# Splitting the reload of the second-layer feature table into per-part DMAs and moving it against the early block loads on the sync queue

A Trainium2 kernel in raw Bass, reviewed for correctness before it was run.

## The reference

~~~python
import numpy as np
import jax
import jax.numpy as jnp
def _softmax(x, axis=-1):
    return jax.nn.softmax(x, axis=axis)
def _gelu(x):
    return jax.nn.gelu(x, approximate=True)
def _silu(x):
    return jax.nn.silu(x)
def _sigmoid(x):
    return jax.nn.sigmoid(x)
def _layernorm(x, axis=-1, eps=1e-5):
    m = jnp.mean(x, axis=axis, keepdims=True)
    v = jnp.var(x, axis=axis, keepdims=True)
    return (x - m) / jnp.sqrt(v + eps)
def _scatter_add(tgt, idx, src, axis=0):
    return tgt.at[idx].add(src)
def _segment_sum(src, seg, n):
    return jax.ops.segment_sum(src, seg, n)
kernel_name = 'mk_adj_preln_d1_adj_128_6d1711'
def setup_inputs(seed: int = 0):
    np.random.seed(seed)
    _w = jnp.asarray
    def _rec_inputs():
        import jax
        import jax.numpy as jnp
        _gk = jax.random.key(seed)
        x = -9.806e-05 + 1 * jax.random.normal(jax.random.fold_in(_gk, 1), (8192, 128), jnp.float32)
        _w = (1.0 + jnp.arange(8192, dtype=jnp.float32)) ** -0.5
        _w = _w / _w.mean()
        _pij = jnp.clip(0.000488281 * _w[:, None] * _w[None, :], 0.0, 1.0)
        _a = jax.random.uniform(jax.random.fold_in(_gk, 2), (8192, 8192)) < _pij
        _a = jnp.logical_or(_a, jnp.eye(8192, dtype=bool))
        _af = _a.astype(jnp.float32)
        _af = _af * jax.random.uniform(jax.random.fold_in(_gk, 3), (8192, 8192), jnp.float32, 0.05, 1)
        adj = _af
        return x, adj
    x, adj = _rec_inputs()
    def _L0_gnn_setup():
        import jax, jax.numpy as jnp
        import numpy as np
        def _lap_mul(A, x):
            d = 1.0 / jnp.sqrt(jnp.sum(A, axis=-1))
            return d[:, None] * (A @ (d[:, None] * x))
        key = jax.random.key(seed)
        k1, k2, k3, k4, k5, k6 = jax.random.split(key, 6)
        N, D_IN, D_OUT = (4096, 128, 128)
        x = jax.random.normal(k1, (N, D_IN), dtype=jnp.float32)
        A = jax.random.uniform(k2, (N, N), dtype=jnp.float32)
        s1 = 1.0 / np.sqrt(D_IN)
        W1 = jax.random.uniform(k3, (D_IN, D_OUT), minval=-s1, maxval=s1, dtype=jnp.float32)
        b1 = jax.random.uniform(k4, (D_OUT,), minval=-s1, maxval=s1, dtype=jnp.float32)
        W2 = jax.random.uniform(k5, (D_IN, D_OUT), minval=-s1, maxval=s1, dtype=jnp.float32)
        b2 = jax.random.uniform(k6, (D_OUT,), minval=-s1, maxval=s1, dtype=jnp.float32)
        return {'x': x, 'A': A, 'W1': W1, 'b1': b1, 'W2': W2, 'b2': b2, 'sigma': 1, 'k': 4}
    _L0_gnn_all = _L0_gnn_setup()
    _L0_gnn_in = {k: v for k, v in _L0_gnn_all.items() if k in ('W1', 'b1', 'W2', 'b2', )}
    del _L0_gnn_all
    return {
        "x": x,
        "adj": adj,
        "L0_gnn_W1": _L0_gnn_in["W1"],
        "L0_gnn_b1": _L0_gnn_in["b1"],
        "L0_gnn_W2": _L0_gnn_in["W2"],
        "L0_gnn_b2": _L0_gnn_in["b2"],
    }
def reference(x, adj, L0_gnn_W1, L0_gnn_b1, L0_gnn_W2, L0_gnn_b2):
    import jax
    import jax.numpy as jnp
    def _L0_gnn_ref(x, A, W1, b1, W2, b2, sigma, k):
        import jax, jax.numpy as jnp
        import numpy as np
        def _lap_mul(A, x):
            d = 1.0 / jnp.sqrt(jnp.sum(A, axis=-1))
            return d[:, None] * (A @ (d[:, None] * x))
        z = _lap_mul(A, x) @ W1 + b1
        z = jax.nn.leaky_relu(z, negative_slope=0.1)
        sq = jnp.sum(z * z, axis=-1)
        d2 = sq[:, None] + sq[None, :] - 2.0 * (z @ z.T)
        d2 = jnp.maximum(d2, 0.0)
        S = jnp.sqrt(d2 + 1e-10)
        S = jnp.exp(-S / (2.0 * sigma))
        order = jnp.argsort(-S, axis=-1)
        ranks = jnp.argsort(order, axis=-1)
        S = jnp.where(ranks < k, S, 0.0)
        A2 = S + A
        out = _lap_mul(A2, x) @ W2 + b2
        return out
    h = jnp.maximum(_layernorm(x, axis=-1), 0.0)
    x = x + _L0_gnn_ref(h, adj, L0_gnn_W1, L0_gnn_b1, L0_gnn_W2, L0_gnn_b2, 1, 4)
    return x
_drawn_inputs = setup_inputs
def setup_inputs(seed=0):
    import zlib
    import numpy as np
    out = dict(_drawn_inputs(seed))
    spreads = {}
    factors = {}
    for name, (base, spread) in spreads.items():
        noise = np.random.default_rng([zlib.crc32(name.encode()), seed]).standard_normal(out[name].shape)
        drawn = base * np.exp(spread * noise) if base else spread * noise
        out[name] = jnp.asarray(drawn.astype(out[name].dtype))
    for name, factor in factors.items():
        out[name] = (out[name] * factor).astype(out[name].dtype)
    return out
~~~

## The kernel before

This version passed the check below.

Parts that the change does not touch are left out, as marked.

~~~python
from contextlib import ExitStack
import concourse.bass as bass
import concourse.mybir as mybir
import numpy as np
P = 128
N = 8192
D = 128
TILES = N // P
SLAB = 512
SLABS = N // SLAB
QT = SLAB // P
QUADS = TILES // QT
GROUPS = 8
SPG = SLABS // GROUPS
QPG = QUADS // GROUPS
PREPS = 4
PREP_SLABS = PREPS
PREP_TILES = TILES // PREPS
BATCHES = QUADS // PREPS
PREP_FIRST = 2
PARTS = 4
PART_QUADS = QUADS // PARTS
PART_TILES = TILES // PARTS
RING = 4
BLOCK = QT * SLAB
HALVES = 2
HALF = BLOCK // HALVES
HIGHS = 4
TOPK = 4
PADT = 2
CHUNKS = (((4, False, True), (3, True, False), (4, False, True), (3, True, False), (2, False, False)),
          ((3, True, True), (4, False, True), (3, True, False), (4, False, False), (2, True, False)))
NCHUNKS = len(CHUNKS[0])
CLAMPS = 2
assert all(sum(c[0] for c in cs) == SLABS and sum(c[2] for c in cs) == CLAMPS for cs in CHUNKS)
EARLY = PART_TILES + 4
EARLY_SLABS = (TILES - EARLY) // QT
LAST_QUADS = QUADS - PART_QUADS
EPS_LN = 1e-5
EPS_DIST = 1e-10
SLOPE = 0.1
def build(nc, x, at_blocks, w1, b1, w2, b2, out, w_table, hw2_table, partials):
    f32, f32r, bf16, u32 = mybir.dt.float32, mybir.dt.float32r, mybir.dt.bfloat16, mybir.dt.uint32
    ALU = mybir.AluOpType
    ACT = mybir.ActivationFunctionType
    AX = mybir.AxisListType
    ds = bass.ds
    x_tiles = x.rearrange("(t p) d -> p t d", p=P)
    out_tiles = out.rearrange("(t p) d -> p t d", p=P)
    hw2_tiles = hw2_table.rearrange("(t p) d -> p t d", p=P)
    w_tiles = w_table.rearrange("(t p) d -> p t d", p=P)
    def known(g):
# ... lines 53 to 69 left out
    ADDS = QUADS - 1
    GATHERS = QT * TOPK
    CONSTANTS = 12
    ADD_CREDIT = RING
    MULT_CREDIT = RING
    HALF_CREDIT = HALVES * RING
    TURN = 1
    ctx = ExitStack()
    with ctx:
        def sb(name, shape, dt=f32):
            return ctx.enter_context(nc.sbuf_tensor(name, shape, dt))
        def sem(name):
            return ctx.enter_context(nc.semaphore(name))
# ... lines 83 to 108 left out
        row0 = at(r3, "row0", [P, N])
        w_all = at(r3, "w_all", [P, TILES, D])
        r4 = room(4 * N)
        y_hi = at(r4, "y_hi", [P, TILES, D], f32r)
# ... lines 113 to 119 left out
        part_in = at(r4 + 18432, "part_in", [P, SLAB])
        part_late = at(r4 + 20480, "part_late", [P, (SLABS - EARLY_SLABS) * SLAB])
        rows = [row0, row1]
        r5 = room(4 * RING * BLOCK)
# ... lines 124 to 126 left out
        a_hi = at(ra, "a_hi", [P, HIGHS, HALF], f32r)
        w_first = at(ra, "w_first", [P, PART_TILES, D])
        part_out = at(ra + 8192, "part_out", [P, SLAB])
        nsq = sb("nsq", [P, N], bf16)
# ... lines 131 to 170 left out
        psum = ctx.enter_context(nc.psum_tensor("psum", [P, 8 * SLAB], f32))
# ... lines 172 to 198 left out
        hw2_stored = sem("hw2_stored")
        hw2_loaded = sem("hw2_loaded")
        folded = sem("folded")
        rowsum_ps = sem("rowsum_ps")
# ... lines 203 to 248 left out
        oT_made = sem("oT_made")
        oT_ps = sem("oT_ps")
        xs_loaded = sem("xs_loaded")
        mix_step = sem("mix_step")
        outs_made = sem("outs_made")
        out_stored = sem("out_stored")
        waits_passed = sem("waits_passed")
        def wait_alone(eng, signal, value):
            eng.wait_ge(signal, value)
            eng.sem_inc(waits_passed, 1)
        def split2(k):
            return k, 16 * ((READS1 + k) // RING + 1), k % RING, k
        def early(slab, pos):
            return (slab * PART_QUADS + (READS2 + pos),
                    slab * (16 * PART_QUADS // RING) + 16 * ((READS1 + READS2 + pos) // RING + 1), pos % RING)
        def split3(slab, pos):
            return (slab * LAST_QUADS + (READS2 + READS3 + pos),
                    slab * (16 * LAST_QUADS // RING) + 16 * ((READS1 + READS2 + READS3 + pos) // RING + 1),
                    pos % RING, slab * LAST_QUADS + (READS2 + pos))
        def arrived(eng, this):
            eng.wait_ge(block_loaded[this[2]], this[1])
        def arrived1(eng, slab, pos):
            eng.wait_ge(block_loaded[pos % RING], slab * (16 * QUADS // RING) + 16 * (pos // RING + 1))
        def products_done(eng, count):
            eng.wait_ge(halves, count * HALVES + HALF_CREDIT)
        def each_tile(eng, tile):
            with eng.Fori(0, PART_TILES // 2 + 1) as pair:
                for u in range(2):
                    tile(lambda k, c=0, u=u: pair * (2 * k) + (u * k + c), u)
            for t in range(PART_TILES + 2, EARLY):
                tile(lambda k, c=0, t=t: t * k + c, t % 2, single=t)
            with eng.Fori(0, EARLY_SLABS) as slab:
                for q in range(QT):
                    tile(lambda k, c=0, q=q: slab * (QT * k) + ((EARLY + q) * k + c), q % 2, slab=slab, q=q)
        block = ctx.enter_context(nc.Block())
        @block.sync
        def _(sp):
            sp.dma_start(xn[:, 0:PREP_TILES, :], x_tiles[:, 0:PREP_TILES, :]).then_inc(x_loaded, 16)
            sp.dma_start(w12[:, 0, :], w1).then_inc(small_loaded, 16)
            sp.dma_start(w12[:, 1, :], w2).then_inc(small_loaded, 16)
            sp.dma_start(b1c[:, :], b1.rearrange("(p a) -> p a", a=1)).then_inc(small_loaded, 16)
            sp.wait_ge(row0_clear, 1)
            sp.dma_start(b2row[0:1, :], b2.rearrange("(a d) -> a d", a=1)).then_inc(small_loaded, 16)
            def load(slab, q, slot):
                sp.dma_start(ring[:, slot, :], at_blocks[slab, q, :, :]).then_inc(block_loaded[slot], 16)
            for g in range(GROUPS):
                with sp.Fori(SPG * g, SPG * (g + 1)) as slab:
                    for pos in range(QUADS):
                        if pos < RING:
                            wait_alone(sp, added, slab * ADDS + (ADD_CREDIT + pos - 3))
                        else:
                            wait_alone(sp, added, slab * ADDS + (ADD_CREDIT + max(pos - RING, 1)))
                        if g and pos < RING:
                            later, later_before = (known(h) - mults_through(h, pos + QUADS - RING)
                                                   for h in (g, g - 1))
                            wait_alone(sp, multiplied, (slab - SPG * g) * (known(g) - later + later_before)
                                       + (MULT_CREDIT + mults_before(g) - later_before))
                        elif g and order1(g)[pos - RING][1]:
                            wait_alone(sp, multiplied, (slab - SPG * g) * known(g)
                                       + (MULT_CREDIT + mults_before(g) + mults_through(g, pos - RING)))
                        load(slab, order1(g)[pos][0], pos % RING)
            def slot_free(this):
                wait_alone(sp, halves, this[0] * HALVES + (HALF_CREDIT - HALVES * (RING - 1)))
            sp.wait_ge(added, ADD_CREDIT + SLABS * ADDS)
            for k, (slab, q) in enumerate(blocks2):
                if k < RING:
                    sp.wait_ge(multiplied, MULT_CREDIT + MULTS1 - known(GROUPS - 1)
                               + mults_through(GROUPS - 1, k + QUADS - RING))
                else:
                    sp.wait_ge(halves, (k - RING + 1) * HALVES + HALF_CREDIT)
                load(slab, q, k % RING)
            def reload(slab, pos):
                slot_free(split3(slab, pos))
                load(slab, PART_QUADS + pos, pos % RING)
            def load_early(slab):
                for pos in range(PART_QUADS):
                    slot_free(early(slab, pos))
                    load(slab, pos, pos)
            def store_w(part):
                sp.wait_ge(w_made, part + 1)
                t = slice(part * PART_TILES, (part + 1) * PART_TILES)
                sp.dma_start(w_tiles[:, t, :], w_all[:, t, :] if part else w_first[:, :, :]).then_inc(w_stored, 16)
            def load_x(slab):
                sp.dma_start(xs[:, :].rearrange("p (c d) -> p c d", d=D),
                             x_tiles[:, ds(slab * QT, QT), :]).then_inc(xs_loaded, 16)
            def store_out(slab):
                sp.dma_start(out_tiles[:, ds(slab * QT, QT), :],
                             outs[:, :].rearrange("p (c d) -> p c d", d=D)).then_inc(out_stored, 16)
            def load_part(slab):
                sp.dma_start(part_in[:, :], partials[:, ds(slab * SLAB, SLAB)]).then_inc(part_loaded, 16)
            def store_part(slab):
                wait_alone(sp, part_saved, slab + (1 + TURN))
                sp.dma_start(partials[:, ds(slab * SLAB, SLAB)], part_out[:, :]).then_inc(part_stored, 16)
            load_early(0)
            sp.wait_ge(hw2_stored, 16 * PREPS)
            sp.dma_start(w_first[:, :, :], hw2_tiles[:, 0:PART_TILES, :]).then_inc(hw2_loaded, 16)
            store_w(0)
            with sp.Fori(1, EARLY_SLABS + 1) as slab:
                load_early(slab)
                store_part(slab - 1)
            load_early(EARLY_SLABS + 1)
            sp.wait_ge(row_free, 2 + TILES - 1)
            sp.dma_start(w_all[:, PART_TILES:, :], hw2_tiles[:, PART_TILES:, :]).then_inc(hw2_loaded, 16)
            with sp.Fori(EARLY_SLABS + 2, SLABS - 1) as slab:
                load_early(slab)
            for part in range(1, PARTS):
                store_w(part)
            load_early(SLABS - 1)
            for pos in range(LAST_QUADS):
                reload(0, pos)
                if pos == RING:
                    sp.wait_ge(part_saved, SLABS + TURN)
                    sp.dma_start(partials[:, EARLY_SLABS * SLAB:], part_late[:, :]).then_inc(part_stored, 16)
            sp.wait_ge(part_stored, 16 * (EARLY_SLABS + 1 + TURN))
            load_part(0)
            for pos in range(LAST_QUADS):
                reload(1, pos)
                if pos == PART_QUADS:
                    load_x(0)
                if pos == PART_QUADS + 3:
                    sp.wait_ge(oT_ps, 1)
                    load_part(1)
            with sp.Fori(2, SLABS) as slab:
                for pos in range(LAST_QUADS):
                    reload(slab, pos)
                    if pos == PART_QUADS:
                        wait_alone(sp, outs_made, slab - 1)
                        store_out(slab - 2)
                    if pos == PART_QUADS + 2:
                        wait_alone(sp, out_stored, (slab - 1) * 16)
                        load_x(slab - 1)
                    if pos == PART_QUADS + 3:
                        wait_alone(sp, oT_ps, slab)
                        load_part(slab)
            sp.wait_ge(outs_made, SLABS - 1)
            store_out(SLABS - 2)
            sp.wait_ge(out_stored, 16 * (SLABS - 1))
            load_x(SLABS - 1)
            sp.wait_ge(outs_made, SLABS)
            store_out(SLABS - 1)
            sp.wait_ge(w_stored, 16 * PARTS)
            sp.wait_ge(out_stored, 16 * SLABS)
        @block.gpsimd
        def _(pool):
            nc.gpsimd.memset(b2row[:, :], 0.0).then_inc(row0_clear, 1)
            made = [0]
            def constant(ins):
                made[0] += 1
                ins.then_inc(const_made, 1)
                pool.wait_ge(const_made, made[0])
            constant(nc.gpsimd.memset(ident[:, :], 0.0))
            constant(nc.gpsimd.affine_select(out=ident[:, :], in_=ident[:, :], compare_op=ALU.not_equal, fill=1.0,
                                             base=0, pattern=[[-1, P]], channel_multiplier=1))
            constant(nc.gpsimd.memset(ones[:, :], 1.0))
            constant(nc.gpsimd.memset(neg_ones[:, :], -1.0))
            constant(nc.gpsimd.memset(eps_ln[:, :], EPS_LN))
            constant(nc.gpsimd.memset(eps_dist[:, :], EPS_DIST))
            constant(nc.gpsimd.memset(part_rows[:, :], 0.0))
            for r in (0, 32, 64):
                constant(nc.gpsimd.memset(part_rows[r:r + 1, :], 1.0))
            constant(nc.gpsimd.memset(z_hi[:, N:N + PADT * P].bitcast(f32), 0.0))
            constant(nc.gpsimd.memset(z_lo[:, N:N + PADT * P].bitcast(f32), 0.0))
            assert made[0] == CONSTANTS
            with pool.Fori(0, SLABS) as slab:
                wait_alone(pool, y_made, slab + 1)
                wait_alone(pool, d_row_ps, slab + TURN)
                nc.gpsimd.tensor_tensor(diag[:, :].rearrange("p (c i) -> p c i", c=QT),
                                        ident[:, :].unsqueeze(1).to_broadcast([P, QT, P]),
                                        deg[:, ds(slab * QT, QT)].unsqueeze(2).to_broadcast([P, QT, P]),
                                        ALU.mult).then_inc(diag_made, 1)
            pool.wait_ge(d_row_ps, SLABS + TURN)
            for u in range(2):
                for z2, z in ((z2_hi, z_hi), (z2_lo, z_lo)):
                    zt = z[:, u * P:(u + 1) * P].bitcast(f32)
                    nc.gpsimd.tensor_tensor(z2[:, u, :], zt, zt, ALU.add).then_inc(z2_made, 1)
            pool.wait_ge(sq_lo_made, SLABS)
            for u in range(2):
                nc.gpsimd.memset(top_v[u][:, :], 0.0).then_inc(tops_clear, 1)
                nc.gpsimd.memset(top_i[u][:, :], 0).then_inc(tops_clear, 1)
            pool.wait_ge(tops_clear, 4)
            def tile(at_tile, u, slab=None, q=None, single=None):
                wait_alone(pool, row_free, at_tile(1, 1))
                for kept, found in ((v_all, top_v), (i_all, top_i)):
                    nc.gpsimd.tensor_copy(kept[:, ds(at_tile(1), 1), :].rearrange("p a k -> p (a k)"),
                                          found[u][:, 0:TOPK]).then_inc(top_saved, 1)
                start = 0
                for i, (size, _, mine) in enumerate(CHUNKS[u]):
                    if mine:
                        wait_alone(pool, score_saved, at_tile(NCHUNKS, i + 1 + 2))
                        part = rows[u][:, start * SLAB:(start + size) * SLAB]
                        nc.gpsimd.tensor_scalar(part, part, 0.0, None, ALU.min).then_inc(clamped, 1)
                    start += size
                wait_alone(pool, score_ps, at_tile(NCHUNKS, NCHUNKS))
                for z2, z in ((z2_hi, z_hi), (z2_lo, z_lo)):
                    zt = z[:, ds(at_tile(P, 2 * P), P)].bitcast(f32)
                    nc.gpsimd.tensor_tensor(z2[:, u, :], zt, zt, ALU.add).then_inc(z2_made, 1)
            each_tile(pool, tile)
            for u in range(2):
                pool.wait_ge(row_free, TILES + 1 + u)
                nc.gpsimd.tensor_copy(v_all[:, TILES + u, :], top_v[u][:, 0:TOPK]).then_inc(top_saved, 1)
                nc.gpsimd.tensor_copy(i_all[:, TILES + u, :], top_i[u][:, 0:TOPK]).then_inc(top_saved, 1)
            pool.wait_ge(top_saved, 2 * (PADT + TILES))
            pool.wait_ge(w_stored, 16 * PARTS)
            def gathers(slab, first):
                if not first:
# ... lines 454 to 467 left out
        def _(act):
# ... lines 469 to 489 left out
            def prepare(part):
# ... lines 491 to 505 left out
                wait_alone(act, hw_saved, (part + 1) * (2 * BATCHES))
                act.dma_start(hw2_tiles[:, ds(part * PREP_TILES, PREP_TILES), :],
                              hw2_out[:, :, :]).then_inc(hw2_stored, 16)
            def sweep1(g, slab, first=False):
# ... lines 510 to 584 left out
            def tile(at_tile, u, slab=None, q=None, single=None):
                def negate(i):
# ... lines 587 to 589 left out
                    nc.scalar.activation(part, part, ACT.Copy, scale=-1.0).then_inc(negated, 1)
                if single == PART_TILES + 2:
                    act.wait_ge(top_saved, 2 * (PADT + PART_TILES))
                    similarities(slice(0, PART_TILES))
                if single == PART_TILES + 3:
                    roots(slice(0, PART_TILES))
                act.wait_ge(row_free, at_tile(1, 1))
                start = 0
# ... lines 598 to 611 left out
            act.wait_ge(top_saved, 2 * (PADT + TILES))
            similarities(slice(PART_TILES, TILES))
            roots(slice(PART_TILES, TILES))
            for part in range(1, PARTS):
                t = slice(part * PART_TILES, (part + 1) * PART_TILES)
                act.wait_ge(w_made, part + 1)
                nc.scalar.activation(w_hi[:, t, :], w_all[:, t, :], ACT.Copy).then_inc(w_hi_made, 1)
            for i in range(SLABS - EARLY_SLABS):
                products_done(act, READS2 + (EARLY_SLABS + i + 1) * PART_QUADS)
                nc.scalar.activation(part_late[:, i * SLAB:(i + 1) * SLAB], bank(7 - i), ACT.Copy).then_inc(part_saved, 1)
            act.wait_ge(part_stored, 16 * (EARLY_SLABS + TURN))
            act.wait_ge(w_stored, 16)
            for pos in range(LAST_QUADS):
# ... lines 625 to 641 left out
        def _(dve):
# ... lines 643 to 672 left out
            LT = PREP_TILES
# ... lines 674 to 712 left out
                if g == 0:
                    sweep1(0, True)
                with dve.Fori(max(SPG * g, 1), SPG * (g + 1)) as slab:
                    sweep1(slab)
            def low_parts(this):
                for hf in range(HALVES):
                    here = slice(hf * HALF, (hf + 1) * HALF)
                    dve.wait_ge(hi_made, this[3] * HALVES + (hf + 1))
                    nc.vector.tensor_tensor(ring_lo[:, this[2], here], ring[:, this[2], here],
                                            a_hi[:, (HALVES * this[2] + hf) % HIGHS, :].bitcast(f32),
                                            ALU.subtract).then_inc(lo_made, 1)
            def split_squares(slab):
                if slab:
                    dve.wait_ge(sq_lo_made, slab)
                dve.wait_ge(sq_hi_made, slab + 1)
                nc.vector.tensor_tensor(rest[:, :], bank(5), nsq[:, ds(slab * SLAB, SLAB)],
                                        ALU.subtract).then_inc(sq_rest, 1)
                dve.wait_ge(sq_mid_made, slab + 1)
                dve.wait_ge(sq_rest, slab + (1 + TURN))
                nc.vector.tensor_tensor(nsq[64:96, ds(slab * SLAB, SLAB)], rest[64:96, :], sq_mid[64:96, :],
                                        ALU.subtract).then_inc(sq_lo_made, 1)
            def z_of(slab):
                up = bank(slab % 4)
                dve.wait_ge(d_row_made, slab + (1 + TURN))
                products_done(dve, start2[slab + 1])
                if slab:
                    dve.wait_ge(zsq_made, slab)
                if slab >= SPG:
                    nc.vector.tensor_tensor(u_sum[:, :], up, xu[:, ds(slab * SLAB, SLAB)],
                                            ALU.add).then_inc(u_step, 1)
                    dve.wait_ge(u_step, slab - (SPG - 1))
                    nc.vector.tensor_tensor(u_sum[:, :], u_sum[:, :], d_row[:, :], ALU.mult).then_inc(z_scaled, 1)
                else:
                    nc.vector.tensor_tensor(u_sum[:, :], up, d_row[:, :], ALU.mult).then_inc(z_scaled, 1)
                dve.wait_ge(z_scaled, slab + 1)
                nc.vector.tensor_scalar(u_sum[:, :], u_sum[:, :], b1c[:, 0:1], None, ALU.add).then_inc(z_shifted, 1)
                dve.wait_ge(z_shifted, slab + 1)
                nc.vector.scalar_tensor_tensor(z_slab[:, :], u_sum[:, :], SLOPE, u_sum[:, :], ALU.mult,
                                               ALU.max).then_inc(z_slab_made, 1)
            def z_low(slab):
                dve.wait_ge(z_hi_made, slab + 1)
                nc.vector.tensor_tensor(z_lo[:, ds(slab * SLAB, SLAB)], z_slab[:, :],
                                        z_hi[:, ds(slab * SLAB, SLAB)].bitcast(f32),
                                        ALU.subtract).then_inc(z_made, 1)
            dve.wait_ge(partial_saved, SLABS - SPG)
            dve.wait_ge(hw2_stored, 16 * PREPS)
            for k in range(READS2 + 4):
                if k < QUADS:
                    dve.wait_ge(y_hi_made, k + 1)
                    t = slice(k * QT, (k + 1) * QT)
                    nc.vector.tensor_tensor(y_lo[:, t, :], hw1[:, t, :], y_hi[:, t, :].bitcast(f32),
                                            ALU.subtract).then_inc(y_lo_made, 1)
                if k < READS2:
                    low_parts(split2(k))
                if k == 2:
                    degrees(SLABS - 1)
                    nc.vector.tensor_copy(rowsum[:, :], row_ps).then_inc(rowsum_saved, 1)
                if k - 3 in start2[1:]:
                    split_squares(start2.index(k - 3) - 1)
                if k in start2[1:]:
                    z_of(start2.index(k) - 1)
                if k - 1 in start2[1:]:
                    z_low(start2.index(k - 1) - 1)
            dve.wait_ge(sq_lo_made, SLABS)
            dve.wait_ge(tops_clear, 4)
            dve.sem_inc(row_free, 2)
            def degrees2(t):
                dve.wait_ge(root2_made, 1 + (t.start > 0))
                inverse_root(deg2[:, t], rowsum[:, t], root[:, t], newton[:, t])
            def sums2(t):
                dve.wait_ge(kern_made, 1 + (t.start > 0))
                step(nc.vector.tensor_reduce(near_sum[:, t], kern[:, t, :], AX.X, ALU.add))
                nc.vector.tensor_tensor(rowsum[:, t], rowsum[:, t], near_sum[:, t], ALU.add).then_inc(sum2_made, 1)
                dve.wait_ge(sum2_made, 1 + (t.start > 0))
            def tile(at_tile, u, slab=None, q=None, single=None):
                if single == PART_TILES + 2:
                    dve.wait_ge(rowsum_saved, 1)
                    sums2(slice(0, PART_TILES))
                if single == PART_TILES + 3:
                    degrees2(slice(0, PART_TILES))
                    dve.wait_ge(hw2_loaded, 16)
                    scale_w(0)
                dve.wait_ge(negated, at_tile(NCHUNKS - CLAMPS, NCHUNKS - CLAMPS))
                wait_alone(dve, clamped, at_tile(CLAMPS, CLAMPS))
                nc.vector.max(top_v[u][:, :], rows[u][:, :]).then_inc(max_found, 1)
                wait_alone(dve, max_found, at_tile(1, 1))
                nc.vector.max_index(top_i[u][:, :], top_v[u][:, :], rows[u][:, :]).then_inc(row_free, 1)
            def scale_w(part):
                t = slice(part * PART_TILES, (part + 1) * PART_TILES)
                w = w_all[:, t, :] if part else w_first[:, :, :]
                nc.vector.tensor_tensor(w, w, deg2[:, t].unsqueeze(2).to_broadcast([P, PART_TILES, D]),
                                        ALU.mult).then_inc(w_made, 1)
            def low_w(part):
                t = slice(part * PART_TILES, (part + 1) * PART_TILES)
                dve.wait_ge(w_hi_made, part)
                nc.vector.tensor_tensor(w_lo[:, t, :], w_all[:, t, :], w_hi[:, t, :].bitcast(f32),
                                        ALU.subtract).then_inc(w_lo_made, 1)
            each_tile(dve, tile)
            sums2(slice(PART_TILES, TILES))
            degrees2(slice(PART_TILES, TILES))
            dve.wait_ge(hw2_loaded, 32)
            for part in range(1, PARTS):
                scale_w(part)
                if part > 1:
                    low_w(part - 1)
            low_w(PARTS - 1)
            def neighbour(slab, c):
                if c == 0:
                    dve.wait_ge(gathered, slab * (16 * GATHERS) + 16 * GATHERS)
                rows_c = gat[:, c * TOPK * D:(c + 1) * TOPK * D]
                g3 = rows_c.rearrange("p (k d) -> p k d", d=D)
                weights = kern[:, ds(slab * QT + c, 1), :].rearrange("p t k -> p (t k)")
                nc.vector.tensor_tensor(g3, g3, weights.unsqueeze(2).to_broadcast([P, TOPK, D]),
                                        ALU.mult).then_inc(near_step, 1)
                wait_alone(dve, near_step, slab * QT + (c + 1))
                nc.vector.tensor_reduce(near[:, c * D:(c + 1) * D], rows_c.rearrange("p (k d) -> p d k", d=D),
                                        AX.X, ALU.add).then_inc(near_made, 1)
            def output(slab, stage):
                m3 = mix[:, :].rearrange("p (c d) -> p c d", d=D)
                if stage == 0:
                    dve.wait_ge(near_made, slab * QT + QT)
                    dve.wait_ge(oT_ps, slab + 1)
                    nc.vector.tensor_tensor(mix[:, :], bank(4), near[:, :], ALU.add).then_inc(mix_step, 1)
                elif stage == 1:
                    wait_alone(dve, mix_step, slab * 3 + 1)
                    nc.vector.tensor_tensor(m3, m3, deg2[:, ds(slab * QT, QT)].unsqueeze(2).to_broadcast([P, QT, D]),
                                            ALU.mult).then_inc(mix_step, 1)
                elif stage == 2:
                    dve.wait_ge(mix_step, slab * 3 + 2)
                    nc.vector.tensor_tensor(m3, m3, b2all[:, :].unsqueeze(1).to_broadcast([P, QT, D]),
                                            ALU.add).then_inc(mix_step, 1)
                else:
                    dve.wait_ge(mix_step, slab * 3 + 3)
                    dve.wait_ge(xs_loaded, slab * 16 + 16)
                    nc.vector.tensor_tensor(outs[:, :], mix[:, :], xs[:, :], ALU.add).then_inc(outs_made, 1)
            for pos in range(LAST_QUADS):
                low_parts(split3(0, pos))
            def last_pass(slab):
                for pos in range(LAST_QUADS):
                    low_parts(split3(slab, pos))
                    if 2 <= pos < 2 + QT:
                        neighbour(slab - 1, pos - 2)
                    if QUADS // 2 <= pos < QUADS // 2 + 4:
                        output(slab - 1, pos - QUADS // 2)
            last_pass(1)
            with dve.Fori(1, SLABS // 2) as pair:
                for odd in range(2):
                    last_pass(pair * 2 + odd)
            for c in range(QT):
                neighbour(SLABS - 1, c)
            for stage in range(4):
                output(SLABS - 1, stage)
        @block.tensor
        def _(pe):
            for signal in (rowsum_ps, d_row_ps):
                pe.sem_inc(signal, TURN)
            pe.wait_ge(const_made, CONSTANTS)
            pe.wait_ge(small_loaded, 64)
            nc.tensor.matmul(bank(4)[:, 0:D], ones[:, :], b2row[:, :], start=True, stop=True).then_inc(b2_ps, 1)
            pe.wait_ge(b2_made, 1)
            pe.sem_inc(multiplied, MULT_CREDIT)
            pe.sem_inc(halves, HALF_CREDIT)
            def prepare(b):
                pe.wait_ge(h_made, b + 1)
                for c in range(QT):
                    ins = nc.tensor.transpose(bank(4)[:, c * P:(c + 1) * P], hs[:, c, :], ident[:, :])
                ins.then_inc(hT_ps, 1)
                pe.wait_ge(hT_made, b + 1)
                for c in range(QT):
                    ins = nc.tensor.matmul(bank(5, 2)[:, c * 2 * D:(c + 1) * 2 * D], hT[:, c * P:(c + 1) * P],
                                           w12[:, :, :].rearrange("p w d -> p (w d)"), start=True, stop=True)
                ins.then_inc(hw_ps, 1)
            def product(dst, q, slot, first, last):
                for c in range(QT):
                    ins = nc.tensor.matmul(dst, hw1[:, q * QT + c, :], ring[:, slot, c * SLAB:(c + 1) * SLAB],
                                           start=first and c == 0, stop=last and c == QT - 1)
                ins.then_inc(multiplied, 1)
            for g in range(GROUPS):
                if g > 2:
                    pe.wait_ge(partial_saved, SPG * (g - 2))
                with pe.Fori(SPG * g, SPG * (g + 1)) as slab:
                    batches = range(BATCHES if g * SPG < PREP_SLABS else 0)
                    first_batches = batches[:PREP_FIRST] if g else batches
                    for j in first_batches:
                        prepare(slab * BATCHES + j)
                    dst = psum[:, ds((slab - SPG * g + SPG * (g % 2)) * SLAB, SLAB)]
                    for pos, (q, mult) in enumerate(order1(g)):
                        if mult:
                            pe.wait_ge(y_made, q + 1)
                            arrived1(pe, slab, pos)
                            product(dst, q, pos % RING, q == 0, q == known(g) - 1)
                    for j in batches[len(first_batches):]:
                        prepare(slab * BATCHES + j)
                    pe.wait_ge(folded, slab * 2 + (2 + TURN))
                    for c in range(QT):
                        ins = nc.tensor.matmul(row_ps[:, ds(slab * QT + c, 1)], colsum[:, c * P:(c + 1) * P],
                                               ones[:, 0:1], start=True, stop=True)
                    ins.then_inc(rowsum_ps, 1)
            def split_product(dst, v_hi, v_lo, q, this, first, last):
                for hf in range(HALVES):
                    turn = this[3] * HALVES + (hf + 1)
# ... lines 914 to 957 left out
            def tile(at_tile, u, slab=None, q=None, single=None):
                pe.wait_ge(z2_made, at_tile(2, 2))
                start = 0
                for i, (size, upper, _) in enumerate(CHUNKS[u]):
# ... lines 962 to 969 left out
                    pe.wait_ge(score_saved, at_tile(NCHUNKS, i + 1))
                    cols = [slice((start + c) * SLAB, (start + c + 1) * SLAB) for c in range(size)]
                    for c, j in enumerate(cols):
                        nc.tensor.matmul(bank(4 * upper + c), z2_hi[:, u, :], z_hi[:, j], start=True, stop=False)
# ... lines 974 to 983 left out
            each_tile(pe, tile)
            pe.wait_ge(part_saved, EARLY_SLABS + TURN)
            for q in range(PART_QUADS):
                early_product(bank(7), EARLY_SLABS, q)
            pe.wait_ge(score_saved, 2 + TILES * NCHUNKS)
            with pe.Fori(EARLY_SLABS + 1, SLABS) as slab:
                for q in range(PART_QUADS):
                    early_product(psum[:, ds(slab * -SLAB + (EARLY_SLABS + 7) * SLAB, SLAB)], slab, q)
            def transposes(slab, first=False):
                pe.wait_ge(oT_made, slab + 1)
# ... lines 994 to 996 left out
                for c in range(QT):
                    here = slice(c * P, (c + 1) * P)
                    nc.tensor.matmul(bank(4)[:, here], oT[:, here], ident[:, :], start=True, stop=False)
                    ins = nc.tensor.matmul(bank(4)[:, here], part_in[:, here], ident[:, :], start=False, stop=True)
                ins.then_inc(oT_ps, 1)
            def last_pass(slab, odd, first=False):
                for pos in range(LAST_QUADS):
                    split_product(bank(odd), w_hi, w_lo, PART_QUADS + pos, split3(slab, pos), pos == 0,
                                  pos == LAST_QUADS - 1)
                    if pos == PART_QUADS - 1:
                        transposes(slab - 1, first)
            pe.wait_ge(w_lo_made, PARTS - 1)
            for pos in range(LAST_QUADS):
                split_product(bank(0), w_hi, w_lo, PART_QUADS + pos, split3(0, pos), pos == 0, pos == LAST_QUADS - 1)
# ... lines 1011 to 1015 left out
def kernel(x, adj, L0_gnn_W1, L0_gnn_b1, L0_gnn_W2, L0_gnn_b2):
# ... lines 1017 to 1027 left out
    aps = {k: nc.dram_tensor(k, list(a.shape), f32, kind="ExternalInput").ap() for k, a in arrays.items()}
    out = nc.dram_tensor("out", [N, D], f32, kind="ExternalOutput").ap()
    w_table = nc.dram_tensor("w_table", [N, D], f32, kind="Internal").ap()
    partials = nc.dram_tensor("partials", [P, N], f32, kind="Internal").ap()
    hw2_table = nc.dram_tensor("hw2_table", [N, D], f32, kind="Internal").ap()
# ... lines 1033 to 1036 left out
~~~

## The change

The reload of `hw2_table` into `w_all` was one 48-tile DMA, issued only after the block loads of slab `EARLY_SLABS + 1`. The new code issues it as three 16-tile DMAs. The first two start as soon as `row0`, whose bytes `w_all` reuses, is free, and the third follows the block loads. VectorE now waits for all four loads on `hw2_loaded` before it scales the parts, so most of the table arrives earlier and the rescaling can begin sooner.

~~~diff
--- before.py
+++ after.py
@@ -345,11 +345,14 @@
             store_w(0)
             with sp.Fori(1, EARLY_SLABS + 1) as slab:
                 load_early(slab)
                 store_part(slab - 1)
-            load_early(EARLY_SLABS + 1)
             sp.wait_ge(row_free, 2 + TILES - 1)
-            sp.dma_start(w_all[:, PART_TILES:, :], hw2_tiles[:, PART_TILES:, :]).then_inc(hw2_loaded, 16)
+            for part in range(1, PARTS):
+                t = slice(part * PART_TILES, (part + 1) * PART_TILES)
+                if part == PARTS - 1:
+                    load_early(EARLY_SLABS + 1)
+                sp.dma_start(w_all[:, t, :], hw2_tiles[:, t, :]).then_inc(hw2_loaded, 16)
             with sp.Fori(EARLY_SLABS + 2, SLABS - 1) as slab:
                 load_early(slab)
             for part in range(1, PARTS):
                 store_w(part)
@@ -809,9 +812,9 @@
                                         ALU.subtract).then_inc(w_lo_made, 1)
             each_tile(dve, tile)
             sums2(slice(PART_TILES, TILES))
             degrees2(slice(PART_TILES, TILES))
-            dve.wait_ge(hw2_loaded, 32)
+            dve.wait_ge(hw2_loaded, 16 * PARTS)
             for part in range(1, PARTS):
                 scale_w(part)
                 if part > 1:
                     low_w(part - 1)
~~~

## The check

The check is the build for the chip, then a run in the instruction-level simulator with its race detector on. The run must end, and the outputs must be finite and agree with the reference within bounds. The ways it can end:

A. it passes
B. a data race: two accesses to the same memory (SBUF, PSUM or DRAM) that nothing orders, a PSUM bank conflict among them
C. a semaphore race: a wait that different increments can meet, or an increment or clear that is not ordered with a wait and can change what the wait sees
D. deadlock or hang: instructions wait on each other for ever, whether the build finds the cycle, the simulator stops, or the run times out
E. NaN or inf turns up in an output or on the way
F. wrong values: finite, but they differ from the reference by more than the check allows
G. a read of memory that was never written or still holds another tile's data, or an access out of bounds
H. the build refuses the kernel: no space, an operand or instruction that the hardware rules do not allow, or a check of the builder such as low-precision accumulation
I. the chip stops the program with an error

## The review, before the run

Constants used: TILES = 64, PARTS = 4, PART_TILES = 16, PART_QUADS = 4, EARLY = 20, EARLY_SLABS = 11, SLABS = 16, NCHUNKS = 5, CLAMPS = 2, RING = 4.

**Reuse of `row0` as `w_all` (least trusted).** Both sit at `r3` and are 32 KiB per partition. The first two DMAs used to be held back by the slab-11 products as well. Now only `sp.wait_ge(row_free, 2 + TILES - 1)` guards them.
- `row_free` starts at 2 and rises by one per `max_index`, so 65 means tiles 0 to 62 are finished.
- `each_tile` runs 18 + 2 + 44 = 64 tiles. Tile 62 has q = 2, so u = 0 and it uses `row0`. Tile 63 has u = 1 and uses `rows[1]`, so no later tile touches `row0`.
- Before its `max`, VectorE waits for `negated` at 3t + 3 and `clamped` at 2t + 2, which covers all five chunks of tile 62.
- ScalarE's saves precede its own negations, and the saves of GpSimd's chunks precede the clamps through `score_saved`.
- VectorE's `max` precedes `max_index` through `max_found`.

Every shown access to `row0` is therefore ordered before 65. PE does not access `row0`, so the dropped ordering through `halves` was not needed for it.

**Count on `hw2_loaded`.** `w_first` gives 16 and the three parts give 48, for a total of 64. The new wait is `16 * PARTS` = 64, so it needs every increment. The Trainium skill's page "DMA: Bandwidth & Descriptors" says an intermediate count does not show which of several DMAs has landed. Only the full total is used here, so completion order does not matter. The earlier wait for 16, at tile 19, cannot be met by the new DMAs: VectorE passes it long before tile 62 raises `row_free` to 65.

**Deadlock.** The queue order is now: wait for `row_free` 65, part 1, part 2, `load_early(12)`, part 3.
- Tiles up to 62 need early blocks only from slabs 0 to 10. The preceding `Fori(1, 12)` has already issued the loads through slab 11, so `row_free` does not depend on `load_early(12)`.
- `load_early(12)` at pos 3 waits for READS2 + 48 products, which is everything through slab 11. PE runs slab 11 after `each_tile`, once `part_saved` is 12. `store_part(10)` already waited for that same 12 earlier on this queue.
- VectorE blocks at 64 only after `sums2` and `degrees2`, by which time it has raised `row_free` to 66. ScalarE's roots and GpSimd's `top_saved` do not need part 3. No cycle appears.

**Transitive ordering for later buffers.** `w_hi` and `w_lo` may share bytes with score operands; their placement is not shown. Part 3 is still issued after `load_early(12)`, so VectorE's wait for 64 still follows the slab-11 products, and with them the scores of tile 63. The ordering before `scale_w`, `w_hi` and `w_lo` is as strong as it was.

**Ring slots.** `load_early(12)` keeps its `slot_free` waits and its slot order, so the per-slot `block_loaded` counts are unchanged. Slabs 13 to 15 follow in the same order.

**Store side.** `store_w(1..3)` still waits for `w_made`, after all loads of `hw2_table` and the scaling of its own part.

**Shapes and coverage.** The slices 16:32, 32:48 and 48:64 cover exactly the old `PART_TILES:` range on both sides. Part 0 is read from `w_first`, never from `w_all`. The source is complete after `sp.wait_ge(hw2_stored, 16 * PREPS)`.

**Builder.** The slice form is the one `store_w` uses. The row wait still sits directly in front of one DMA, and the block waits still use `wait_alone`. No allocation changes.

**Numerics and PSUM.** The values are identical. No PSUM access or operand is altered.

The remaining doubt is a left-out line that waits on `hw2_loaded` or places another live buffer at `r3`. Every visible use of `w_all` goes through `w_made` or this wait, and the full-width `row0` already occupied the same bytes.

Chances: A 93%, B 3%, C 1%, D 1.5%, E 0.2%, F 0.5%, G 0.4%, H 0.3%, I 0.1%.

Forecast: A.

## The result

The version passed the check.

## An earlier try

An earlier version of this change failed with a semaphore race:

~~~text
SemaphoreRace: DVE (I-7661) waits for semaphore $128 hw2_loaded >= 32, which can be met by SP (I-2005) (incremented it to 32) and also by SP (I-2019) (incremented it to 64): on hardware the wait may pass after either.
~~~

From that version to this one:

~~~diff
--- before.py
+++ after.py
@@ -807,20 +807,20 @@
                                         ALU.mult).then_inc(w_made, 1)
             def low_w(part):
                 t = slice(part * PART_TILES, (part + 1) * PART_TILES)
                 dve.wait_ge(w_hi_made, part)
                 nc.vector.tensor_tensor(w_lo[:, t, :], w_all[:, t, :], w_hi[:, t, :].bitcast(f32),
                                         ALU.subtract).then_inc(w_lo_made, 1)
             each_tile(dve, tile)
             sums2(slice(PART_TILES, TILES))
             degrees2(slice(PART_TILES, TILES))
+            dve.wait_ge(hw2_loaded, 16 * PARTS)
             for part in range(1, PARTS):
-                dve.wait_ge(hw2_loaded, 16 * (part + 1))
                 scale_w(part)
                 if part > 1:
                     low_w(part - 1)
             low_w(PARTS - 1)
             def neighbour(slab, c):
                 if c == 0:
                     dve.wait_ge(gathered, slab * (16 * GATHERS) + 16 * GATHERS)
                 rows_c = gat[:, c * TOPK * D:(c + 1) * TOPK * D]
                 g3 = rows_c.rearrange("p (k d) -> p k d", d=D)
~~~

## Which parts matter

Each of these was run through the same check:

- the change without its part at lines 349 to 351 (from `load_early(EARLY_SLABS + 1)`) of the kernel before: deadlocked ("DeadlockException: Deadlock detected! / simulate(): machine quiescent with 26 timeline(s) still parked — deadlock: /   core 0 I-13927: parked on SemWait { wait: SyncWait { sync_type: semaphore, id: 104, ant_name: Some("block_loaded0"), wait_mode: sem_ge_reg, wait_value: None, wait_reg: Some("PE_tmp_12400") }, receive_overhead_ns: 12 }")
- the change without its part at lines 813 to 813 (from `dve.wait_ge(hw2_loaded, 32)`) of the kernel before: failed with a semaphore race ("SemaphoreRace: DVE (I-7661) waits for semaphore $128 hw2_loaded >= 32, which can be met by SP (I-2005) (incremented it to 32) and also by SP (I-2019) (incremented it to 64): on hardware the wait may pass after either.")

## Why

**The count on `hw2_loaded` is what the runs decide.** Four DMAs raise this semaphore by 16 each: one for `w_first`, and three from `sp.dma_start(w_all[:, t, :], hw2_tiles[:, t, :]).then_inc(hw2_loaded, 16)`. The total is 64. VectorE waits with `dve.wait_ge(hw2_loaded, 16 * PARTS)`, which is 64, so every increment is needed and the order in which the parts land does not matter.

Two runs show the smaller count failing. The earlier try waited inside the loop for `16 * (part + 1)`, and 32 was its value for part 1. The change without its wait edit kept `dve.wait_ge(hw2_loaded, 32)`. Both ended in the same SemaphoreRace: the wait for 32 can be met by SP I-2005 and also by SP I-2019. In both, several part DMAs on one semaphore can be in flight, and 32 does not say which of them has landed. In the kernel before, 32 was the full total, so the same number was sound there.

The run without the sync-queue edit shows the opposite slip. SP comes first in the code and then issues only one DMA for `w_all`, so the total is 32. VectorE, later in the code, waits for 64 and can never pass.

Reading on from there, `w_made` never reaches 2 and SP stops at `store_w(1)`. That call stands before `load_early(SLABS - 1)`, so the last slab's early blocks are not loaded. The one parked wait printed is on `block_loaded0` with a PE register, which fits this chain. The message does not print the VectorE wait. Together the two runs show that the two edits need each other.

**The wait for 16 stays safe.** VectorE passes `dve.wait_ge(hw2_loaded, 16)` at tile 19. SP issues the part DMAs only after `sp.wait_ge(row_free, 2 + TILES - 1)`, which is 65, and VectorE raises `row_free` to 65 at the end of tile 62. Only the `w_first` DMA can therefore meet that wait. If the part DMAs could run before tile 19, this wait would have the same fault as the one for 32 (not run).

**`w_all` over `row0`.** Both are placed at `r3`. Tiles 0 to 62 give `row_free` 65. Tile 62 is the last even tile and so the last on `rows[0]`, and its `max_index` carries the increment. VectorE's waits on `negated`, `clamped` and `max_found` put the other visible work on that row before it.

The old place behind `load_early(EARLY_SLABS + 1)` added a wait for the slab-11 products, but no visible wait makes those products follow VectorE's reading of tile 62's row. `row_free` was the guard for those reads in both versions. A wait for 64 would let the DMA write the row while tile 62 still reads it (not run).

**No cycle from the new order.** Tile 62 is slab 10, q = 2 of `each_tile`. The loop `sp.Fori(1, EARLY_SLABS + 1)` has already issued the loads through slab 11, so `row_free` 65 does not depend on `load_early(EARLY_SLABS + 1)`. That call waits at its last position for the products through slab 11. PE reaches those after `each_tile`, before its wait on `w_lo_made`, which follows the scaling of parts 1 to 3.

**Not settled.** No run issues all three parts before `load_early(EARLY_SLABS + 1)`, so whether part 3 must stay behind it is open. No run weakens the `row_free` wait. The placement of `w_hi` and `w_lo` and some row accesses are in lines left out, so for those the pass itself is the evidence. Whether the kernel got faster is not shown.

## On a chip

The Trainium skill's page "DMA: Bandwidth & Descriptors" says that data has landed only at the full semaphore count, and that DMAs in flight on one semaphore can fill each other's count. The wait for the total of 64 therefore rests on a rule measured on hardware. No chip run is shown, so the result there and any gain in time are open.

## The review in hindsight

The forecast was right. The deciding step was "Only the full total is used here, so completion order does not matter", together with the count of 16 plus 48 against `16 * PARTS`. The earlier try and the run with the old wait both fail exactly where that sentence would no longer hold.

The review also closed the less obvious wait for 16, by showing that VectorE passes it long before tile 62 raises `row_free` to 65. Its deadlock section counted the `slot_free` wait correctly, to the products through slab 11.

One point of weight: it called the reuse of `row0` the place of least trust and gave C 1%. The failing neighbours shown are two semaphore races and one deadlock, all on the `hw2_loaded` count. The passing run reported no race on `row0`, but no run weakened its guard, so whether it was the weakest place is neither confirmed nor refuted.

## What to carry to other kernels

When one DMA is split into several on the same semaphore, recount every wait on it: a value that was the full total before becomes an intermediate value, which different DMAs can meet when several are in flight. Where several of these DMAs can be in flight at a wait that is to cover them, check that its value is the running total of every increment that can have been issued on the semaphore by then, the earlier ones included, or give each piece its own semaphore, as the skill page advises. Change the issuing side and the waiting side together: here either edit alone failed, one with a race and the other with a deadlock. For an earlier wait on the same semaphore, find the chain that keeps the new increments behind it.
